# Output-layer attention scores moved to two float32r passes over a high/low split, with one split semaphore per attention and a resized SBUF reservation

A Trainium2 kernel in raw Bass, reviewed for correctness before it was run.

## The reference

~~~python
import numpy as np
import jax
import jax.numpy as jnp
def _softmax(x, axis=-1):
    return jax.nn.softmax(x, axis=axis)
def _gelu(x):
    return jax.nn.gelu(x, approximate=True)
def _silu(x):
    return jax.nn.silu(x)
def _sigmoid(x):
    return jax.nn.sigmoid(x)
def _layernorm(x, axis=-1, eps=1e-5):
    m = jnp.mean(x, axis=axis, keepdims=True)
    v = jnp.var(x, axis=axis, keepdims=True)
    return (x - m) / jnp.sqrt(v + eps)
def _scatter_add(tgt, idx, src, axis=0):
    return tgt.at[idx].add(src)
def _segment_sum(src, seg, n):
    return jax.ops.segment_sum(src, seg, n)
kernel_name = 'mk_adj_resnorm_d4_adj_512_6e130a'
def setup_inputs(seed: int = 0):
    np.random.seed(seed)
    _w = jnp.asarray
    def _rec_inputs():
        import jax
        import jax.numpy as jnp
        _gk = jax.random.key(seed)
        x = -0.000929 + 1 * jax.random.normal(jax.random.fold_in(_gk, 1), (128, 64, 512), jnp.float32)
        _a = jax.random.bernoulli(jax.random.fold_in(_gk, 2), 0.125, (64, 64))
        adj = _a.astype(jnp.int32)
        return x, adj
    x, adj = _rec_inputs()
    def _L0_gnn_setup():
        import jax, jax.numpy as jnp
        import numpy as np
        B, K, DIN, DOUT = (32, 64, 512, 512)
        key = jax.random.key(seed)
        k1, k2, k3, k4 = jax.random.split(key, 4)
        x = jax.random.normal(k1, (B, K, DIN), dtype=jnp.float32)
        adj = jax.random.randint(k2, (K, K), 0, 2, dtype=jnp.int32)
        W = jax.random.normal(k3, (DOUT, 2 * DIN), dtype=jnp.float32) * 0.02
        b = jax.random.normal(k4, (DOUT,), dtype=jnp.float32) * 0.02
        return {'x': x, 'adj': adj, 'W': W, 'b': b}
    _L0_gnn_all = _L0_gnn_setup()
    _L0_gnn_in = {k: v for k, v in _L0_gnn_all.items() if k in ('W', 'b', )}
    del _L0_gnn_all
    def _L1_gnn_setup():
        import jax, jax.numpy as jnp
        import numpy as np
        LEAKY_ALPHA = 0.01
        NEG_INF = -1000000000.0
        LN_EPS = 1e-05
        def _gat_heads(x, adj, W, a):
            O = W.shape[-1]
            Wh = jnp.einsum('bnf,hfo->bhno', x, W)
            f1 = jnp.einsum('bhno,ho->bhn', Wh, a[:, :O])
            f2 = jnp.einsum('bhno,ho->bhn', Wh, a[:, O:])
            e = f1[:, :, :, None] + f2[:, :, None, :]
            e = jnp.where(e > 0, e, LEAKY_ALPHA * e)
            e = jnp.where(adj[None, None] > 0, e, NEG_INF)
            attn = jax.nn.softmax(e, axis=-1)
            return jnp.einsum('bhnm,bhmo->bhno', attn, Wh)
        key = jax.random.key(seed)
        ks = jax.random.split(key, 10)
        B, N, F_in, F_hid, H, F_out, D_ff = (8, 2048, 512, 512, 4, 512, 512)
        s = 0.05
        return {'enc_inputs': jax.random.normal(ks[0], (B, N, F_in), jnp.float32), 'adj': jax.random.randint(ks[1], (N, N), 0, 2, jnp.int32), 'W_heads': jax.random.normal(ks[2], (H, F_in, F_hid), jnp.float32) * s, 'a_heads': jax.random.normal(ks[3], (H, 2 * F_hid), jnp.float32) * s, 'W_out': jax.random.normal(ks[4], (H * F_hid, F_out), jnp.float32) * s, 'a_out': jax.random.normal(ks[5], (2 * F_out,), jnp.float32) * s, 'w1': jax.random.normal(ks[6], (F_out, D_ff), jnp.float32) * s, 'b1': jnp.zeros((D_ff,), jnp.float32), 'w2': jax.random.normal(ks[7], (D_ff, F_out), jnp.float32) * s, 'b2': jnp.zeros((F_out,), jnp.float32), 'ln_gamma': jnp.ones((F_out,), jnp.float32), 'ln_beta': jnp.zeros((F_out,), jnp.float32)}
    _L1_gnn_all = _L1_gnn_setup()
    _L1_gnn_in = {k: v for k, v in _L1_gnn_all.items() if k in ('W_heads', 'a_heads', 'W_out', 'a_out', 'w1', 'b1', 'w2', 'b2', 'ln_gamma', 'ln_beta', )}
    del _L1_gnn_all
    def _L2_gnn_setup():
        import jax, jax.numpy as jnp
        import numpy as np
        B, N, D = (8, 2048, 512)
        NEG_SLOPE = 0.2
        key = jax.random.key(seed)
        k1, k2, k3, k4, k5 = jax.random.split(key, 5)
        x = jax.random.normal(k1, (B, N, D), dtype=jnp.float32)
        adj = jax.random.randint(k2, (N, N), 0, 2, dtype=jnp.int32)
        adj = jnp.maximum(adj, jnp.eye(N, dtype=jnp.int32))
        W = jax.random.normal(k3, (D, D), dtype=jnp.float32) * (1.0 / np.sqrt(D))
        a_src = jax.random.normal(k4, (D,), dtype=jnp.float32) * (1.0 / np.sqrt(D))
        a_dst = jax.random.normal(k5, (D,), dtype=jnp.float32) * (1.0 / np.sqrt(D))
        return {'x': x, 'adj': adj, 'W': W, 'a_src': a_src, 'a_dst': a_dst}
    _L2_gnn_all = _L2_gnn_setup()
    _L2_gnn_in = {k: v for k, v in _L2_gnn_all.items() if k in ('W', 'a_src', 'a_dst', )}
    del _L2_gnn_all
    def _L3_gnn_setup():
        import jax, jax.numpy as jnp
        import numpy as np
        B, N, D = (8, 2048, 512)
        NEG_SLOPE = 0.2
        key = jax.random.key(seed)
        k1, k2, k3, k4, k5 = jax.random.split(key, 5)
        x = jax.random.normal(k1, (B, N, D), dtype=jnp.float32)
        adj = jax.random.randint(k2, (N, N), 0, 2, dtype=jnp.int32)
        adj = jnp.maximum(adj, jnp.eye(N, dtype=jnp.int32))
        W = jax.random.normal(k3, (D, D), dtype=jnp.float32) * (1.0 / np.sqrt(D))
        a_src = jax.random.normal(k4, (D,), dtype=jnp.float32) * (1.0 / np.sqrt(D))
        a_dst = jax.random.normal(k5, (D,), dtype=jnp.float32) * (1.0 / np.sqrt(D))
        return {'x': x, 'adj': adj, 'W': W, 'a_src': a_src, 'a_dst': a_dst}
    _L3_gnn_all = _L3_gnn_setup()
    _L3_gnn_in = {k: v for k, v in _L3_gnn_all.items() if k in ('W', 'a_src', 'a_dst', )}
    del _L3_gnn_all
    return {
        "x": x,
        "adj": adj,
        "L0_gnn_W": _L0_gnn_in["W"],
        "L0_gnn_b": _L0_gnn_in["b"],
        "L1_gnn_W_heads": _L1_gnn_in["W_heads"],
        "L1_gnn_a_heads": _L1_gnn_in["a_heads"],
        "L1_gnn_W_out": _L1_gnn_in["W_out"],
        "L1_gnn_a_out": _L1_gnn_in["a_out"],
        "L1_gnn_w1": _L1_gnn_in["w1"],
        "L1_gnn_b1": _L1_gnn_in["b1"],
        "L1_gnn_w2": _L1_gnn_in["w2"],
        "L1_gnn_b2": _L1_gnn_in["b2"],
        "L1_gnn_ln_gamma": _L1_gnn_in["ln_gamma"],
        "L1_gnn_ln_beta": _L1_gnn_in["ln_beta"],
        "L2_gnn_W": _L2_gnn_in["W"],
        "L2_gnn_a_src": _L2_gnn_in["a_src"],
        "L2_gnn_a_dst": _L2_gnn_in["a_dst"],
        "L3_gnn_W": _L3_gnn_in["W"],
        "L3_gnn_a_src": _L3_gnn_in["a_src"],
        "L3_gnn_a_dst": _L3_gnn_in["a_dst"],
    }
def reference(x, adj, L0_gnn_W, L0_gnn_b, L1_gnn_W_heads, L1_gnn_a_heads, L1_gnn_W_out, L1_gnn_a_out, L1_gnn_w1, L1_gnn_b1, L1_gnn_w2, L1_gnn_b2, L1_gnn_ln_gamma, L1_gnn_ln_beta, L2_gnn_W, L2_gnn_a_src, L2_gnn_a_dst, L3_gnn_W, L3_gnn_a_src, L3_gnn_a_dst):
    import jax
    import jax.numpy as jnp
    def _L0_gnn_ref(x, adj, W, b):
        import jax, jax.numpy as jnp
        import numpy as np
        B, K, DIN, DOUT = (32, 64, 512, 512)
        Din = x.shape[-1]
        Wi, Wj = (W[:, :Din], W[:, Din:])
        mi = jnp.einsum('bkd,od->bko', x, Wi)
        mj = jnp.einsum('bkd,od->bko', x, Wj)
        a = adj.astype(x.dtype)
        deg = a.sum(axis=1)
        out = deg[None, :, None] * (mi + b) + jnp.einsum('ij,bjo->bio', a, mj)
        return out
    def _L1_gnn_ref(enc_inputs, adj, W_heads, a_heads, W_out, a_out, w1, b1, w2, b2, ln_gamma, ln_beta):
        import jax, jax.numpy as jnp
        import numpy as np
        LEAKY_ALPHA = 0.01
        NEG_INF = -1000000000.0
        LN_EPS = 1e-05
        def _gat_heads(x, adj, W, a):
            O = W.shape[-1]
            Wh = jnp.einsum('bnf,hfo->bhno', x, W)
            f1 = jnp.einsum('bhno,ho->bhn', Wh, a[:, :O])
            f2 = jnp.einsum('bhno,ho->bhn', Wh, a[:, O:])
            e = f1[:, :, :, None] + f2[:, :, None, :]
            e = jnp.where(e > 0, e, LEAKY_ALPHA * e)
            e = jnp.where(adj[None, None] > 0, e, NEG_INF)
            attn = jax.nn.softmax(e, axis=-1)
            return jnp.einsum('bhnm,bhmo->bhno', attn, Wh)
        B, N, _ = enc_inputs.shape
        h = jax.nn.elu(_gat_heads(enc_inputs, adj, W_heads, a_heads))
        h = jnp.transpose(h, (0, 2, 1, 3)).reshape(B, N, -1)
        out = _gat_heads(h, adj, W_out[None], a_out[None])[:, 0]
        out = jax.nn.elu(out)
        ffn = jnp.maximum(out @ w1 + b1, 0.0) @ w2 + b2
        y = ffn + out
        mu = jnp.mean(y, axis=-1, keepdims=True)
        var = jnp.var(y, axis=-1, keepdims=True)
        return (y - mu) / jnp.sqrt(var + LN_EPS) * ln_gamma + ln_beta
    def _L2_gnn_ref(x, adj, W, a_src, a_dst):
        import jax, jax.numpy as jnp
        import numpy as np
        B, N, D = (8, 2048, 512)
        NEG_SLOPE = 0.2
        Wh = jnp.einsum('bnd,de->bne', x, W)
        e_src = jnp.einsum('bnd,d->bn', Wh, a_src)
        e_dst = jnp.einsum('bnd,d->bn', Wh, a_dst)
        logits = e_src[:, :, None] + e_dst[:, None, :]
        logits = jnp.where(logits >= 0, logits, NEG_SLOPE * logits)
        mask = (adj == 0)[None, :, :]
        logits = jnp.where(mask, -jnp.inf, logits)
        attn = jax.nn.softmax(logits, axis=-1)
        attn = jnp.nan_to_num(attn, nan=0.0)
        out = jnp.einsum('bnm,bmd->bnd', attn, Wh)
        return out
    def _L3_gnn_ref(x, adj, W, a_src, a_dst):
        import jax, jax.numpy as jnp
        import numpy as np
        B, N, D = (8, 2048, 512)
        NEG_SLOPE = 0.2
        Wh = jnp.einsum('bnd,de->bne', x, W)
        e_src = jnp.einsum('bnd,d->bn', Wh, a_src)
        e_dst = jnp.einsum('bnd,d->bn', Wh, a_dst)
        logits = e_src[:, :, None] + e_dst[:, None, :]
        logits = jnp.where(logits >= 0, logits, NEG_SLOPE * logits)
        mask = (adj == 0)[None, :, :]
        logits = jnp.where(mask, -jnp.inf, logits)
        attn = jax.nn.softmax(logits, axis=-1)
        attn = jnp.nan_to_num(attn, nan=0.0)
        out = jnp.einsum('bnm,bmd->bnd', attn, Wh)
        return out
    x = _layernorm(x + _L0_gnn_ref(x, adj, L0_gnn_W, L0_gnn_b), axis=-1)
    x = _layernorm(x + _L1_gnn_ref(x, adj, L1_gnn_W_heads, L1_gnn_a_heads, L1_gnn_W_out, L1_gnn_a_out, L1_gnn_w1, L1_gnn_b1, L1_gnn_w2, L1_gnn_b2, L1_gnn_ln_gamma, L1_gnn_ln_beta), axis=-1)
    x = _layernorm(x + _L2_gnn_ref(x, adj, L2_gnn_W, L2_gnn_a_src, L2_gnn_a_dst), axis=-1)
    x = _layernorm(x + _L3_gnn_ref(x, adj, L3_gnn_W, L3_gnn_a_src, L3_gnn_a_dst), axis=-1)
    return x
_drawn_inputs = setup_inputs
def setup_inputs(seed=0):
    import zlib
    import numpy as np
    out = dict(_drawn_inputs(seed))
    spreads = {'L1_gnn_b1': (0.0, 0.1),
     'L1_gnn_b2': (0.0, 0.1),
     'L1_gnn_ln_gamma': (1.0, 0.2),
     'L1_gnn_ln_beta': (0.0, 0.1)}
    factors = {}
    for name, (base, spread) in spreads.items():
        noise = np.random.default_rng([zlib.crc32(name.encode()), seed]).standard_normal(out[name].shape)
        drawn = base * np.exp(spread * noise) if base else spread * noise
        out[name] = jnp.asarray(drawn.astype(out[name].dtype))
    for name, factor in factors.items():
        out[name] = (out[name] * factor).astype(out[name].dtype)
    return out
~~~

## The kernel before

This version passed the check below.

Parts that the change does not touch are left out, as marked.

~~~python
from contextlib import ExitStack
import concourse.bass as bass
from concourse import mybir
F32 = mybir.dt.float32
F32R = mybir.dt.float32r
I32 = mybir.dt.int32
ALU = mybir.AluOpType
ACT = mybir.ActivationFunctionType
AX_X = mybir.AxisListType.X
P = 128
D = 512
KC = D // P
NODES = 64
HEADS = 4
LN_EPS = 1e-5
SLOPE_L1 = 0.01
SLOPE_L23 = 0.2
MASKED_L1 = -1e9
MASKED_L23 = -3e38
def ge(eng, sem, value):
    if not isinstance(value, int) or value > 0:
        eng.wait_ge(sem, value)
def capped(n, most):
    return min(n, most) if isinstance(n, int) else n
def split_passes(hi_lhs, lo_lhs, hi_rhs, lo_rhs):
    return ((hi_lhs, hi_rhs), (hi_lhs, lo_rhs), (lo_lhs, hi_rhs))
def product(nc, out, lhs, rhs, chunks, first=True, last=True):
    n = len(chunks)
    for c, (kl, kr) in enumerate(chunks):
        passes = split_passes(lhs[0][:, kl, :], lhs[1][:, kl, :], rhs[0][:, kr, :], rhs[1][:, kr, :])
        for q, (a, b) in enumerate(passes):
            ins = nc.tensor.matmul(out, a, b, start=first and c == 0 and q == 0,
                                   stop=last and c == n - 1 and q == 2)
    return ins
class Attention:
    def __init__(self, nc, mem, ctx, name, heads, slope, scores_psum, turned_psum, mask=None, f_parts=1):
        def sb(n, shape, dt=F32):
            return mem.enter_context(nc.sbuf_tensor(f"{name}_{n}", shape, dt))
        def sem(n):
            return ctx.enter_context(nc.semaphore(f"{name}_{n}"))
        self.heads, self.slope, self.mask = heads, slope, mask
        self.f_parts = f_parts
        self.scores_psum = scores_psum
        self.turned_psum = turned_psum
        self.f = sb("f", [P, 2 * heads])
        self.diag = sb("diag", [P, heads, NODES])
        self.e1 = sb("e1", [P, heads, NODES])
        self.e2 = sb("e2", [P, heads, NODES])
        self.ex = sb("ex", [P, heads, NODES])
        self.peak = sb("peak", [P, heads])
        self.total = sb("total", [P, heads])
        self.inv = sb("inv", [P, heads])
        self.prob = sb("prob", [P, heads, 2, NODES])
        self.turned = sb("turned", [P, heads, P])
        self.pause = sb("pause", [P, 1])
        self.zeroed = sem("zeroed")
        self.f_ready, self.diag_ready, self.scores_done = sem("f_ready"), sem("diag_ready"), sem("scores_done")
        self.summed, self.leaky, self.masked = sem("summed"), sem("leaky"), sem("masked")
        self.peaked, self.exp_ready, self.inverted = sem("peaked"), sem("exp_ready"), sem("inverted")
        self.prob_ready, self.turned_done, self.turned_ready = (
            sem("prob_ready"), sem("turned_done"), sem("turned_ready"))
    def pool_zero(self, nc):
        nc.gpsimd.memset(self.turned[:], 0.0).then_inc(self.zeroed, 1)
    def pool_diag(self, nc, pool, t, i64):
        pool.wait_ge(self.f_ready, self.f_parts * t + (self.f_parts + 1) // 2)
        ge(pool, self.scores_done, t)
        shape = [P, self.heads, NODES]
        nc.gpsimd.tensor_tensor(self.diag[:], i64[:, None, :].to_broadcast(shape),
                                self.f[:, 0:self.heads, None].to_broadcast(shape),
                                ALU.mult).then_inc(self.diag_ready, 1)
    def pe_scores(self, nc, pe, t, same_graph):
        pe.wait_ge(self.diag_ready, t + 1)
        ge(pe, self.summed, t)
        nc.tensor.matmul(self.scores_psum, same_graph[:], self.diag[:].rearrange("p h j -> p (h j)"),
                         start=True, stop=True).then_inc(self.scores_done, 1)
    def dve_before_exp(self, nc, dve, t, fill):
        shape = [P, self.heads, NODES]
        dve.wait_ge(self.scores_done, t + 1)
        dve.wait_ge(self.f_ready, self.f_parts * (t + 1))
        ge(dve, self.exp_ready, t)
        nc.vector.tensor_tensor(self.e1[:], self.scores_psum.rearrange("p (h j) -> p h j", h=self.heads),
                                self.f[:, self.heads:, None].to_broadcast(shape), ALU.add
                                ).then_inc(self.summed, 1)
        dve.wait_ge(self.summed, t + 1)
        nc.vector.scalar_tensor_tensor(self.e2[:], self.e1[:], self.slope, self.e1[:], ALU.mult, ALU.max
                                       ).then_inc(self.leaky, 1)
        dve.wait_ge(self.leaky, t + 1)
        nc.vector.memset(self.pause[:], 0.0)
        nc.vector.copy_predicated(self.e2[:], self.mask[:, None, :].to_broadcast(shape),
                                  fill[:, 0:1, None].to_broadcast(shape)).then_inc(self.masked, 1)
        dve.wait_ge(self.masked, t + 1)
        nc.vector.tensor_reduce(self.peak[:], self.e2[:], AX_X, ALU.max, negate=True
                                ).then_inc(self.peaked, 1)
    def act_exp(self, nc, act, t):
# ... lines 95 to 103 left out
    def pool_prob(self, nc, pool, t):
# ... lines 105 to 107 left out
        for g in range(2):
            ins = nc.gpsimd.tensor_tensor(self.prob[:, :, g, :], self.ex[:],
                                          self.inv[:, :, None].to_broadcast([P, self.heads, NODES]), ALU.mult)
        ins.then_inc(self.prob_ready, 1)
    def pe_turn(self, nc, pe, t, ident):
        pe.wait_ge(self.prob_ready, t + 1)
        ge(pe, self.turned_ready, 2 * t)
        for h in range(self.heads):
            ins = nc.tensor.transpose(self.turned_psum[:, h, :],
                                      self.prob[:, h, :, :].rearrange("p g j -> p (g j)"), ident[:])
        ins.then_inc(self.turned_done, 1)
# ... lines 119 to 125 left out
class HeadAttention:
    def __init__(self, nc, mem, ctx, name, kept, diag, ones, mask):
        def sb(n, shape, dt=F32):
            return mem.enter_context(nc.sbuf_tensor(f"{name}_{n}", shape, dt))
        def sem(n):
            return ctx.enter_context(nc.semaphore(f"{name}_{n}"))
        self.mask = mask
        self.scores_psum = self.turned_psum = self.prob = None
        self.shape = [P, HEADS, NODES]
        self.f = sb("f", [P, 2, 2 * HEADS])
        self.diag, self.ones = diag[:], ones
        self.e1, self.ex = kept[:, 2], kept[:, 3]
        self.f_halves = sb("f_halves", [P, 2 * HEADS], F32R)
        self.peak = sb("peak", [P, HEADS])
        self.total = sb("total", [P, HEADS])
        self.inv = sb("inv", [P, HEADS])
        self.turned = sb("turned", [P, 2, HEADS, NODES])
        self.pause = sb("pause", [P, 1])
        self.f_ready = [sem("f_ready0"), sem("f_ready1")]
        self.f_hi_made, self.f_lo_made = sem("f_hi_made"), sem("f_lo_made")
        self.diag_ready, self.scores_done = sem("diag_ready"), sem("scores_done")
        self.summed, self.leaky, self.masked = sem("summed"), sem("leaky"), sem("masked")
        self.peaked, self.shifted, self.exp_ready = sem("peaked"), sem("shifted"), sem("exp_ready")
        self.totalled, self.inverted, self.prob_ready = sem("totalled"), sem("inverted"), sem("prob_ready")
        self.turned_done, self.turned_ready = sem("turned_done"), sem("turned_ready")
    def pool_diag(self, nc, pool, t, p, j, i64):
        pool.wait_ge(self.f_ready[j], 8 * p + HEADS)
        ge(pool, self.scores_done, t)
        hi, lo = self.f_halves[:, 0:HEADS], self.f_halves[:, HEADS:2 * HEADS]
        nc.gpsimd.tensor_tensor(hi, self.f[:, j, 0:HEADS], self.ones[:, 0:HEADS], ALU.mult
                                ).then_inc(self.f_hi_made, 1)
        pool.wait_ge(self.f_hi_made, t + 1)
        nc.gpsimd.tensor_tensor(lo, self.f[:, j, 0:HEADS], hi.bitcast(F32), ALU.subtract
                                ).then_inc(self.f_lo_made, 1)
        pool.wait_ge(self.f_lo_made, t + 1)
        shape = [P, 2 * HEADS, NODES]
        nc.gpsimd.tensor_tensor(self.diag, i64[:, None, :].to_broadcast(shape),
                                self.f_halves[:, :, None].bitcast(F32).to_broadcast(shape),
                                ALU.mult).then_inc(self.diag_ready, 1)
    def pe_scores(self, nc, pe, t, same_graph):
        pe.wait_ge(self.diag_ready, t + 1)
        ge(pe, self.summed, t)
        for half in range(2):
            ins = nc.tensor.matmul(self.scores_psum, same_graph[:].bitcast(F32R),
                                   self.diag[:, half * HEADS:(half + 1) * HEADS, :].rearrange("p h j -> p (h j)"),
                                   start=half == 0, stop=half == 1)
        ins.then_inc(self.scores_done, 1)
    def dve_before_exp(self, nc, dve, t, p, j, fill):
        dve.wait_ge(self.scores_done, t + 1)
        dve.wait_ge(self.f_ready[j], 8 * p + 2 * HEADS)
        ge(dve, self.exp_ready, t)
        nc.vector.tensor_tensor(self.e1, self.scores_psum.rearrange("p (h j) -> p h j", h=HEADS),
                                self.f[:, j, HEADS:, None].to_broadcast(self.shape), ALU.add
                                ).then_inc(self.summed, 1)
        dve.wait_ge(self.summed, t + 1)
        nc.vector.scalar_tensor_tensor(self.e1, self.e1, SLOPE_L1, self.e1, ALU.mult, ALU.max
                                       ).then_inc(self.leaky, 1)
        dve.wait_ge(self.leaky, t + 1)
        nc.vector.memset(self.pause[:], 0.0)
        nc.vector.copy_predicated(self.e1, self.mask[:, None, :].to_broadcast(self.shape),
                                  fill[:, 0:1, None].to_broadcast(self.shape)).then_inc(self.masked, 1)
        dve.wait_ge(self.masked, t + 1)
        nc.vector.reduce_max(self.peak[:], self.e1, AX_X).then_inc(self.peaked, 1)
        dve.wait_ge(self.peaked, t + 1)
        nc.vector.tensor_tensor(self.e1, self.e1, self.peak[:, :, None].to_broadcast(self.shape),
                                ALU.subtract).then_inc(self.shifted, 1)
    def act_exp(self, nc, act, t):
        act.wait_ge(self.shifted, t + 1)
# ... lines 194 to 222 left out
class Norm:
    def __init__(self, nc, ctx, name, shifted=False):
        def sb(n, shape):
            return ctx.enter_context(nc.sbuf_tensor(f"{name}_{n}", shape, F32))
        def sem(n):
            return ctx.enter_context(nc.semaphore(f"{name}_{n}"))
# ... lines 229 to 262 left out
class SlotAttention:
    def __init__(self, nc, ctx, name, slot, cols, scores_psum, turned_psum):
        def sem(n):
            return ctx.enter_context(nc.semaphore(f"{name}_{n}"))
# ... lines 267 to 298 left out
class SlotNorm:
    def __init__(self, nc, ctx, name, cols, shifted=False):
        def sem(n):
            return ctx.enter_context(nc.semaphore(f"{name}_{n}"))
# ... lines 303 to 318 left out
    def pool_rstd(self, nc, pool, t, used, consts):
# ... lines 320 to 327 left out
        if self.shifted:
            pool.wait_ge(self.rstd_ready, t + 1)
            pool.wait_ge(self.less_ready, t + 1)
            nc.gpsimd.tensor_tensor(self.shift, self.less, self.rstd, ALU.mult).then_inc(self.shift_ready, 1)
def gnn_stack_kernel(nc, x, x_turned, adj, W0T, b0, Wh, ah, Wo, ao, w1, b1, w2, b2, gamma, beta,
                     W2, a2s, a2d, W3, a3s, a3d, out):
    B, N, _ = x.shape
    T = B * N // P
    x_rows = x.rearrange("b n d -> (b n) d")
    out_rows = out.rearrange("b n d -> (b n) d")
    x1_rows = nc.dram_tensor("x1_scratch", (B * N, D), F32).ap()
    att_rows = nc.dram_tensor("att_scratch", (T * P, D), F32).ap()
    v_rows = nc.dram_tensor("v_scratch", (2, (HEADS + 2) * D), F32).ap()
    att_hi_rows = nc.dram_tensor("att_hi_scratch", (T * P, D), F32).ap()
    att_lo_rows = nc.dram_tensor("att_lo_scratch", (T * P, D), F32).ap()
# ... lines 343 to 346 left out
    with ExitStack() as top:
        def sb(n, shape, dt=F32):
            return top.enter_context(nc.sbuf_tensor(n, shape, dt))
        def sem(n):
            return top.enter_context(nc.semaphore(n))
        NQ = 2 * HEADS * KC
# ... lines 353 to 355 left out
        VB = (HEADS + 2) * KC
# ... lines 357 to 364 left out
        with ExitStack() as brief:
            w_first = brief.enter_context(nc.sbuf_tensor("w_first", [P, KC, D], F32))
# ... lines 367 to 371 left out
        NV = 2 * HEADS
        TR = 2
        kept = w_first[:, TR:KC, :].rearrange("p a (b h n) -> p (a b) h n", b=2, h=HEADS)
        at = HeadAttention(nc, top, top, "ah", kept, diag_halves, ones, mask1)
        with ExitStack() as brief:
            brief.enter_context(nc.sbuf_tensor("below_w0_more", [P, 2 * NQ - KC, D], F32))
            w0_more = brief.enter_context(nc.sbuf_tensor("w0_more", [P, KC, D], F32))
        big_hi = held.enter_context(nc.sbuf_tensor("big_hi", [P, NQ, D], F32R))
        big_lo = held.enter_context(nc.sbuf_tensor("big_lo", [P, NQ, D], F32R))
# ... lines 381 to 383 left out
        with ExitStack() as ctx:
            def sb(n, shape, dt=F32):
                return ctx.enter_context(nc.sbuf_tensor(n, shape, dt))
            def sem(n):
                return ctx.enter_context(nc.semaphore(n))
            XR, UN = 2, 4
            GROUP = 2 * KC
            WP = 2
# ... lines 392 to 410 left out
            wj_psum = ctx.enter_context(nc.psum_tensor("wj_psum", [P, D], F32))
            wi_psum = [ctx.enter_context(nc.psum_tensor(f"wi_psum{b}", [P, D], F32)) for b in range(2)]
            nb_psum = [ctx.enter_context(nc.psum_tensor(f"nb_psum{b}", [P, D], F32)) for b in range(2)]
            junk = ctx.enter_context(nc.psum_tensor("junk0", [P, D], F32))
            early_turn = ctx.enter_context(nc.psum_tensor("early_turn", [P, KC, P], F32))
            early_scores = ctx.enter_context(nc.psum_tensor("early_scores", [P, D], F32))
# ... lines 417 to 423 left out
            DOTS = 2 * (HEADS + 2) * KC
# ... lines 425 to 511 left out
            def _(pool):
                nc.gpsimd.memset(ident[:], 0.0).then_inc(zeros_set, 1)
                nc.gpsimd.memset(i64[:], 0.0).then_inc(zeros_set, 1)
                nc.gpsimd.memset(adj_bd, 0.0).then_inc(zeros_set, 1)
                nc.gpsimd.memset(same_graph[:], 0.0).then_inc(zeros_set, 1)
                for k, value in enumerate((LN_EPS, -0.5, -1.0)):
                    nc.gpsimd.memset(norm_consts[:, k:k + 1], value).then_inc(consts_set, 1)
                nc.gpsimd.memset(fill1[:], MASKED_L1).then_inc(consts_set, 1)
                nc.gpsimd.memset(ones[:], 1.0).then_inc(consts_set, 1)
                pool.wait_ge(zeros_set, 4)
                for g in range(2):
                    r = slice(g * NODES, (g + 1) * NODES)
                    pool.wait_ge(zeros_set, 4 + g)
                    nc.gpsimd.memset(same_graph[r, r], 1.0).then_inc(consts_set, 1)
                    pool.wait_ge(consts_set, 6 + g)
                    nc.gpsimd.affine_select(out=i64[:], in_=i64[:], compare_op=ALU.not_equal, fill=1.0,
# ... lines 528 to 587 left out
            def _(act):
# ... lines 589 to 595 left out
                def x_hi(t, b):
                    act.wait_ge(turned_loaded[b], count(t, b))
                    ge(act, wi_done, t - 1)
                    nc.scalar.copy(xT[b][0][:], xf[b][:]).then_inc(xT_hi_ready, 1)
                def step(t, b, more=True):
                    if more:
                        x_hi(t + 1, 1 - b)
# ... lines 603 to 645 left out
            def _(dve):
# ... lines 647 to 650 left out
                nc.vector.reduce_sum(deg[:], adj_f, AX_X).then_inc(setup_step, 1)
                nc.vector.tensor_scalar(mask1[:], adj_f, 0.0, None, ALU.is_le).then_inc(setup_step, 1)
                nc.vector.tensor_scalar(bias23[:], adj_f, 0.0, MASKED_L23, ALU.is_equal, ALU.mult
                                        ).then_inc(setup_step, 1)
                nc.vector.tensor_scalar(zero_f, adj_f, 0.0, None, ALU.is_equal).then_inc(setup_step, 1)
                for g in range(2):
                    r = slice(g * NODES, (g + 1) * NODES)
# ... lines 658 to 660 left out
                dve.wait_ge(setup_step, 5)
                nc.vector.tensor_scalar(gate[:], none[:], -1.0, 1.0, ALU.mult, ALU.add).then_inc(setup_step, 1)
                dve.wait_ge(bd_turned, 1)
                nc.vector.tensor_copy(adj_T[:], nb_psum[1][:, 0:P]).then_inc(adj_T_ready, 1)
# ... lines 665 to 668 left out
                for k in range(2 * KC // WP):
                    first = (k * WP + KC) % (2 * KC)
                    dve.wait_ge(w0_hi_ready, k + 1)
                    nc.vector.tensor_tensor(w0[1][:, first:first + WP, :], w0f[k],
                                            w0[0][:, first:first + WP, :].bitcast(F32),
                                            ALU.subtract).then_inc(w0_lo_ready, 1)
                    if k == 0:
                        x_lo(0, 0)
                    if k == 1:
                        dve.wait_ge(b0_loaded, 16)
                        nc.vector.tensor_scalar(db[:], db[:], deg[:], None, ALU.mult).then_inc(setup_step, 1)
                def keep_f(i):
                    p, j = i // 2, i % 2
# ... lines 682 to 737 left out
            def _(pe):
                def products(t, r):
# ... lines 740 to 758 left out
                    nc.tensor.matmul(nb_psum[b][:], adj_T[:], wj[0][:], start=True, stop=False)
                    nc.tensor.matmul(nb_psum[b][:], adj_T[:], wj[1][:], start=False, stop=True).then_inc(nb_done, 1)
                pe.wait_ge(consts_set, 8)
                pe.wait_ge(bd_ready, 2)
                nc.tensor.transpose(nb_psum[1][:, 0:P], adj_bd, ident[:]).then_inc(bd_turned, 1)
                pe.wait_ge(adj_T_ready, 1)
                for r in range(UN):
# ... lines 766 to 806 left out
        with ExitStack() as ctx:
            early = ExitStack()
            def sb(n, shape, dt=F32):
                return early.enter_context(nc.sbuf_tensor(n, shape, dt))
            def sem(n):
                return ctx.enter_context(nc.semaphore(n))
            def pb(n, shape):
                return ctx.enter_context(nc.psum_tensor(n, shape, F32))
            PAIRS = T // 2
            EARLY = 4
            TAIL = 5 * D + 2 * KC
# ... lines 818 to 827 left out
            BLK = 32
# ... lines 829 to 837 left out
            SO, SH, ST = NODES, P, 3 * P
            at.prob = sb("ah_prob", [P, HEADS, 2, NODES])
            at.scores_psum = smallp[:, SH:SH + HEADS * NODES]
            at.turned_psum = shared[:].rearrange("p (h n) -> p h n", h=HEADS)
            ao_ = Attention(nc, early, ctx, "ao", 1, SLOPE_L1, smallp[:, SO:SO + NODES],
# ... lines 843 to 857 left out
            R = 4
            early.close()
            held.close()
            def late(n, shape, dt=F32):
                return ctx.enter_context(nc.sbuf_tensor(n, shape, dt))
            w_hi = late("w_hi", [P, 4 * KC, D], F32R)
            attS = [(late("att_hi0", [P, KC, 2 * P], F32R), late("att_lo0", [P, KC, 2 * P], F32R))]
            stage = [w_first, late("w_second", [P, KC, D])]
            h1, still_first = late("h1", [P, D]), late("still_first", [P, D])
            h1T_hi0, g3_terms = late("h1T_hi0", [P, KC, 2 * P], F32R), late("g3_terms", [P, 2, D])
            h1T = [(h1T_hi0, late("h1T_lo0", [P, KC, 2 * P], F32R))]
            w_lo = late("w_lo", [P, 4 * KC, D], F32R)
            att = [late(f"att{b}", [P, D]) for b in range(2)]
            x1 = [late(f"x1r{b}", [P, D]) for b in range(2)]
            x1b, y, z1 = late("x1b", [P, D]), late("y", [P, D]), late("z1", [P, D])
            x2 = [late(f"x2_{r}", [P, D]) for r in range(R)]
            cols = late("cols", [P, D])
            x3 = [late(f"x3_{r}", [P, D]) for r in range(R)]
            res, gamma_row, beta_row = late("res", [P, D]), late("gamma_row", [P, D]), late("beta_row", [P, D])
            h1T.append((late("h1T_hi1", [P, KC, 2 * P], F32R), late("h1T_lo1", [P, KC, 2 * P], F32R)))
            g2_agg = (late("g2_agg_hi", [P, KC, P], F32R), late("g2_agg_lo", [P, KC, P], F32R))
            g3_rows = late("g3_v_row", [P, 2, D])
            attS.append((late("att_hi1", [P, KC, 2 * P], F32R), late("att_lo1", [P, KC, 2 * P], F32R)))
            g3_agg = (late("g3_agg_hi", [P, KC, P], F32R), late("g3_agg_lo", [P, KC, P], F32R))
            g3_z = late("g3_z", [P, D])
            still_layer1 = late("still_layer1", [P, TAIL])
            g2_rows, g2_terms, g2_z = late("g2_v_row", [P, 2, D]), late("g2_terms", [P, 2, D]), late("g2_z", [P, D])
            late("still_rows", [P, 2 * D])
            g2_own, g3_own = late("g2_own", [P, D]), late("g3_own", [P, D])
            still_out, b1_col = late("still_out", [P, 552]), late("b1_col", [P, KC])
            bank_b = hp[0]
            agg_2, agg_3 = (bank.rearrange("p (c n) -> p c n", c=KC) for bank in (agg[:, 0, :], shared[:]))
            small_2, small_3 = agg[:, 1, :], smallp[:]
            n_y = SlotNorm(nc, ctx, "ny", cols[:, 0:64])
            n_1 = SlotNorm(nc, ctx, "n1", cols[:, 64:128], shifted=True)
            class Gat:
                def __init__(self, name, q, agg, small, sums, own, at, rows, terms, aggS, z):
                    self.q, self.agg, self.sums = q, agg, sums
                    self.att = SlotAttention(nc, ctx, name, own, cols[:, at:at + 64], small[:, 0:NODES],
                                             small[:, NODES:NODES + P].rearrange("p (h n) -> p h n", h=1))
                    self.norm = SlotNorm(nc, ctx, name + "_n", cols[:, at + 64:at + 128], shifted=True)
                    self.v_row, self.terms, self.aggS, self.z = rows, terms, aggS, z
                    self.agg_done, self.agg_hi_ready, self.agg_lo_ready = (
                        sem(name + "_agg_done"), sem(name + "_agg_hi_ready"), sem(name + "_agg_lo_ready"))
                    self.sums_done, self.z_ready, self.x_ready = (
# ... lines 903 to 956 left out
            def _(sp):
# ... lines 958 to 966 left out
                sp.dma_start(ao_row[:], ao.partition_broadcast(P).rearrange("p (k o) -> p k o", o=D)
                             ).then_inc(a_loaded, 16)
                sp.dma_start(b2_col[:], b2.rearrange("(c p) -> p c", p=P), allow_slow_non_contiguous=True).then_inc(cols_loaded, 16)
                sp.dma_start(b1_col[:], b1.rearrange("(c p) -> p c", p=P), allow_slow_non_contiguous=True).then_inc(cols_loaded, 16)
                def load_dots(t):
                    sp.wait_ge(terms_ready, NV * (t - EARLY))
# ... lines 973 to 1083 left out
            def _(pool):
                nc.gpsimd.sem_clear(layer0_sems)
                ao_.pool_zero(nc)
                def products_of(t, p, j, ks):
                    for k in ks:
# ... lines 1089 to 1094 left out
                        elif not isinstance(t, int) or t > EARLY:
                            ge(pool, at.f_ready[1 - j], NV * (p - 1 + j) + NV + k - TR + 1)
                        nc.gpsimd.tensor_tensor(terms[:, k % TR, :], xd[:], v_row[:, k, :], ALU.mult
                                                ).then_inc(terms_ready, 1)
                def split_att(s, j):
                    pool.wait_ge(att_hi_made, s + 1)
                    nc.gpsimd.tensor_tensor(who[j][:].bitcast(F32R), attT[:], att_hi[:].bitcast(F32), ALU.subtract
                                            ).then_inc(att_lo_made, 1)
                    if isinstance(s, int) and s == 0:
                        pool.wait_ge(cols_loaded, 32)
                    pool.wait_ge(att_lo_made, s + 1)
                    nc.gpsimd.tensor_tensor(attT[:].rearrange("p (c n) -> p c n", c=KC),
                                            attT[:].rearrange("p (c n) -> p c n", c=KC),
                                            b2_col[:, :, None].to_broadcast([P, KC, P]), ALU.add
                                            ).then_inc(att_b2_made, 1)
                def step(p):
                    m = p - 1
                    if pair(p + 1):
                        if later(p):
                            products_of(2 * p + 3, p + 1, 1, range(2, 4))
                        at.pool_prob(nc, pool, 2 * p + 2)
                        if later(p):
                            products_of(2 * p + 3, p + 1, 1, range(4, 5))
                    if pair(p - 2):
                        split_att(2 * (p - 2) + 1, 1)
                    if pair(p + 1):
                        if later(p):
                            products_of(2 * p + 3, p + 1, 1, range(5, 6))
                        at.pool_diag(nc, pool, 2 * p + 3, p + 1, 1, i64)
                        if later(p):
                            products_of(2 * p + 3, p + 1, 1, range(6, 7))
                    if pair(m):
                        ao_.pool_diag(nc, pool, 2 * m, i64)
                    if pair(p + 1):
                        if later(p):
                            products_of(2 * p + 3, p + 1, 1, range(7, NV))
                    if fresh(p + 2):
                        products_of(2 * p + 4, p + 2, 0, range(0, 2))
                    if pair(m):
                        ao_.pool_prob(nc, pool, 2 * m)
                    if pair(p + 1):
                        at.pool_prob(nc, pool, 2 * p + 3)
                    if fresh(p + 2):
                        products_of(2 * p + 4, p + 2, 0, range(2, 3))
                    if pair(m):
                        ao_.pool_diag(nc, pool, 2 * m + 1, i64)
                    if fresh(p + 2):
                        products_of(2 * p + 4, p + 2, 0, range(3, 6))
                    if pair(p + 2):
                        at.pool_diag(nc, pool, 2 * p + 4, p + 2, 0, i64)
                    if pair(m):
                        ao_.pool_prob(nc, pool, 2 * m + 1)
                    if fresh(p + 2):
                        products_of(2 * p + 4, p + 2, 0, range(6, NV))
                    if pair(m):
                        split_att(2 * m, 0)
                    if pair(p + 2):
                        products_of(2 * p + 5, p + 2, 1, range(0, 2))
                at.pool_diag(nc, pool, 2, 1, 0, i64)
                run(pool, step, first=0)
                def products3(g, t, k, x, ready):
# ... lines 1156 to 1158 left out
                    ge(pool, g.att.f_ready, 2 * t + k - 1)
                    nc.gpsimd.tensor_tensor(g.terms[:, k, :], x, g.v_row[:, k, :], ALU.mult
                                            ).then_inc(g.terms_ready, 1)
                def diag3(g, t):
                    pool.wait_ge(g.att.f_ready, 2 * t + 1)
                    ge(pool, g.att.scores_done, t)
                    nc.gpsimd.tensor_tensor(g.att.diag[:, 0, :], i64[:],
                                            g.att.f[:, 0:1].to_broadcast([P, NODES]), ALU.mult
                                            ).then_inc(g.att.diag_ready, 1)
                def shift_x1(n, r):
# ... lines 1169 to 1184 left out
                    if live(n, 1):
                        for k in range(2):
                            products3(g2, n - 1, k, x2[(r - 1) % R][:], x2_ready)
                        diag3(g2, n - 1)
                    if live(n, 3):
                        for k in range(2):
                            products3(g3, n - 3, k, x3[(r - 3) % R][:], g2.x_ready)
                    if isinstance(n, int) and n == 2:
                        split_att(T - 1, 1)
                m = PAIRS - 1
                split_att(2 * m - 1, 1)
                g2.att.pool_zero(nc)
                pool.wait_ge(h_done, 8 * PAIRS)
                pool.wait_ge(at.turned_done, T)
                g3.att.pool_zero(nc)
                ao_.pool_diag(nc, pool, 2 * m, i64)
                ao_.pool_prob(nc, pool, 2 * m)
                ao_.pool_diag(nc, pool, 2 * m + 1, i64)
                pool.wait_ge(rows_loaded, 32)
                shift_x1(0, 0)
                ao_.pool_prob(nc, pool, 2 * m + 1)
                n_y.pool_rstd(nc, pool, 0, z1_ready, norm_consts)
                n_1.pool_rstd(nc, pool, 0, x2_ready, norm_consts)
                for k in range(2):
                    products3(g2, 0, k, x2[0][:], x2_ready)
                diag3(g2, 0)
                shift_x1(1, 1)
                split_att(2 * m, 0)
                pool.wait_ge(wo_done, 8 * PAIRS)
                run3(pool, step3)
            @block.scalar
            def _(act):
                def dots(t, p, j, ks):
# ... lines 1218 to 1503 left out
            def _(dve):
                def y_lo(p, q, j, side):
                    dve.wait_ge(y_hi_ready, 2 * (4 * p + 2 * q + j) + side + 1)
                    own = slice(j * P, (j + 1) * P)
                    nc.vector.tensor_tensor(
                        yT[1][:, side, :, own].rearrange("p c (g n) -> p g c n", g=2),
                        agg[:].rearrange("p g (h c n) -> p h g c n", h=2, c=KC)[:, side],
                        yT[0][:, side, :, own].bitcast(F32).rearrange("p c (g n) -> p g c n", g=2),
                        ALU.subtract).then_inc(y_lo_ready, 1)
                def elu(k, half):
                    dve.wait_ge(ex_ready, 2 * k + half + 1)
# ... lines 1515 to 1519 left out
                def h_lo(k, half):
                    dve.wait_ge(hT_hi_ready, 2 * k + half + 1)
                    own = slice(2 * half, 2 * half + 2)
                    nc.vector.tensor_tensor(hT[1][:, own, :].rearrange("p c n -> p (c n)"), ex[half][:],
                                            hT[0][:, own, :].bitcast(F32).rearrange("p c n -> p (c n)"),
                                            ALU.subtract).then_inc(hT_lo_ready, 1)
                def out_f(s, j, junk=junk, fresh_junk=False):
                    dve.wait_ge(who_ready, s + 1)
# ... lines 1528 to 1535 left out
                    nc.vector.tensor_tensor_reduce(
                        out=junk, in0=who[j][:], in1=ao_row[:, 0, :], scale=1.0, scalar=0.0,
                        op0=ALU.mult, op1=ALU.add, accum_out=ao_.f[:, 1:2]).then_inc(fo_part, 1)
                    dve.wait_ge(fo_part, s + 1)
                    nc.vector.tensor_tensor_reduce(
                        out=junk, in0=who[j][:], in1=ao_row[:, 1, :], scale=1.0, scalar=0.0,
                        op0=ALU.mult, op1=ALU.add, accum_out=ao_.f[:, 0:1]).then_inc(ao_.f_ready, 1)
                def out_elu(s):
                    dve.wait_ge(exo_ready, s + 1)
# ... lines 1545 to 1642 left out
                def scores(g, t):
                    a = g.att
                    dve.wait_ge(a.scores_done, t + 1)
                    dve.wait_ge(a.f_ready, 2 * t + 2)
                    nc.vector.scalar_tensor_tensor(a.e1[:, 0, :], a.scores_psum, a.f[:, 1:2], bias23[:],
# ... lines 1648 to 1667 left out
                def after_exp(g, t):
# ... lines 1669 to 1672 left out
                    dve.wait_ge(a.inverted, t + 1)
                    nc.vector.tensor_scalar(a.inv[:], a.inv[:], gate[:], None, ALU.mult).then_inc(a.gated, 1)
                def h1_lo(i, r):
                    _, own, b = halves(i, r)
                    dve.wait_ge(h1T_hi_ready, i + 1)
                    nc.vector.tensor_tensor(h1T[b][1][:, own, :].rearrange("p c n -> p (c n)"), h1[:],
                                            h1T[b][0][:, own, :].bitcast(F32).rearrange("p c n -> p (c n)"),
                                            ALU.subtract).then_inc(h1T_lo_ready, 1)
                def first_norm(t, r):
                    dve.wait_ge(y_done, t + 1)
# ... lines 1683 to 1689 left out
                    nc.vector.scalar_tensor_tensor(y[:], y[:], n_y.mv[:, 0:1], gamma_row[:],
                                                   ALU.subtract, ALU.mult).then_inc(scaled, 1)
                def second_norm(t):
                    dve.wait_ge(scaled, t + 1)
                    dve.wait_ge(n_y.rstd_ready, t + 1)
                    dve.wait_ge(x1b_ready, t + 1)
                    ge(dve, x2_ready, t)
                    nc.vector.scalar_tensor_tensor(z1[:], y[:], n_y.rstd, x1b[:], ALU.mult, ALU.add).then_inc(z1_ready, 1)
                    dve.wait_ge(z1_ready, t + 1)
                    n_1.dve_stats(nc, dve, t, z1[:])
# ... lines 1700 to 1771 left out
            def _(pe):
# ... lines 1773 to 1912 left out
                def spread(g, t):
                    pe.wait_ge(g.att.diag_ready, t + 1)
                    ge(pe, g.att.turned_ready, 2 * t)
                    nc.tensor.matmul(g.att.scores_psum, same_graph[:], g.att.diag[:, 0, :],
                                     start=True, stop=True).then_inc(g.att.scores_done, 1)
                def first_half(i, r, bank=hp[1]):
                    first, _, b = halves(i, r)
# ... lines 1920 to 2014 left out
_INS = ['x', 'adj', 'L0_gnn_W', 'L0_gnn_b', 'L1_gnn_W_heads', 'L1_gnn_a_heads', 'L1_gnn_W_out', 'L1_gnn_a_out',
        'L1_gnn_w1', 'L1_gnn_b1', 'L1_gnn_w2', 'L1_gnn_b2', 'L1_gnn_ln_gamma', 'L1_gnn_ln_beta',
        'L2_gnn_W', 'L2_gnn_a_src', 'L2_gnn_a_dst', 'L3_gnn_W', 'L3_gnn_a_src', 'L3_gnn_a_dst']
def kernel(**inputs):
# ... lines 2019 to 2024 left out
    for name in _INS:
# ... lines 2026 to 2030 left out
        args.append(nc.dram_tensor(f"in_{name}", a.shape, _mybir.dt.from_np(a.dtype), kind="ExternalInput").ap())
        if name == 'x':
# ... lines 2033 to 2036 left out
            args.append(nc.dram_tensor("in_x_turned", turned.shape, _mybir.dt.from_np(turned.dtype),
                                       kind="ExternalInput").ap())
    shape = inputs['x'].shape
    out = nc.dram_tensor("out_0", shape, _mybir.dt.float32, kind="ExternalOutput").ap()
# ... lines 2041 to 2044 left out
~~~

## The change

The single-head attention `ao_` broadcast its per-node term through a plain fp32 matmul against `same_graph`. It now follows the four-head attention: GpSimd rounds `f` to float32r, keeps the remainder, spreads both halves on a diagonal, and the PE sums two float32r matmuls in PSUM. Both classes now count the two split steps on one semaphore, `f_made`, so the total number of semaphores stays the same. The reservation `still_out` grows so that the later layout still keeps clear of the enlarged `ao_` buffers.

~~~diff
--- before.py
+++ after.py
@@ -42,9 +42,10 @@
         self.f_parts = f_parts
         self.scores_psum = scores_psum
         self.turned_psum = turned_psum
         self.f = sb("f", [P, 2 * heads])
-        self.diag = sb("diag", [P, heads, NODES])
+        self.f_halves = sb("f_halves", [P, 2], F32R)
+        self.diag = sb("diag", [P, 2, NODES], F32R)
         self.e1 = sb("e1", [P, heads, NODES])
         self.e2 = sb("e2", [P, heads, NODES])
         self.ex = sb("ex", [P, heads, NODES])
         self.peak = sb("peak", [P, heads])
@@ -53,27 +54,35 @@
         self.prob = sb("prob", [P, heads, 2, NODES])
         self.turned = sb("turned", [P, heads, P])
         self.pause = sb("pause", [P, 1])
         self.zeroed = sem("zeroed")
+        self.f_made = sem("f_made")
         self.f_ready, self.diag_ready, self.scores_done = sem("f_ready"), sem("diag_ready"), sem("scores_done")
         self.summed, self.leaky, self.masked = sem("summed"), sem("leaky"), sem("masked")
         self.peaked, self.exp_ready, self.inverted = sem("peaked"), sem("exp_ready"), sem("inverted")
         self.prob_ready, self.turned_done, self.turned_ready = (
             sem("prob_ready"), sem("turned_done"), sem("turned_ready"))
     def pool_zero(self, nc):
         nc.gpsimd.memset(self.turned[:], 0.0).then_inc(self.zeroed, 1)
-    def pool_diag(self, nc, pool, t, i64):
+    def pool_diag(self, nc, pool, t, i64, ones):
         pool.wait_ge(self.f_ready, self.f_parts * t + (self.f_parts + 1) // 2)
         ge(pool, self.scores_done, t)
-        shape = [P, self.heads, NODES]
+        hi, lo = self.f_halves[:, 0:1], self.f_halves[:, 1:2]
+        nc.gpsimd.tensor_tensor(hi, self.f[:, 0:1], ones[:, 0:1], ALU.mult).then_inc(self.f_made, 1)
+        pool.wait_ge(self.f_made, 2 * t + 1)
+        nc.gpsimd.tensor_tensor(lo, self.f[:, 0:1], hi.bitcast(F32), ALU.subtract).then_inc(self.f_made, 1)
+        pool.wait_ge(self.f_made, 2 * t + 2)
+        shape = [P, 2, NODES]
         nc.gpsimd.tensor_tensor(self.diag[:], i64[:, None, :].to_broadcast(shape),
-                                self.f[:, 0:self.heads, None].to_broadcast(shape),
+                                self.f_halves[:, :, None].bitcast(F32).to_broadcast(shape),
                                 ALU.mult).then_inc(self.diag_ready, 1)
     def pe_scores(self, nc, pe, t, same_graph):
         pe.wait_ge(self.diag_ready, t + 1)
         ge(pe, self.summed, t)
-        nc.tensor.matmul(self.scores_psum, same_graph[:], self.diag[:].rearrange("p h j -> p (h j)"),
-                         start=True, stop=True).then_inc(self.scores_done, 1)
+        for half in range(2):
+            ins = nc.tensor.matmul(self.scores_psum, same_graph[:].bitcast(F32R), self.diag[:, half, :],
+                                   start=half == 0, stop=half == 1)
+        ins.then_inc(self.scores_done, 1)
     def dve_before_exp(self, nc, dve, t, fill):
         shape = [P, self.heads, NODES]
         dve.wait_ge(self.scores_done, t + 1)
         dve.wait_ge(self.f_ready, self.f_parts * (t + 1))
@@ -141,9 +150,9 @@
         self.inv = sb("inv", [P, HEADS])
         self.turned = sb("turned", [P, 2, HEADS, NODES])
         self.pause = sb("pause", [P, 1])
         self.f_ready = [sem("f_ready0"), sem("f_ready1")]
-        self.f_hi_made, self.f_lo_made = sem("f_hi_made"), sem("f_lo_made")
+        self.f_made = sem("f_made")
         self.diag_ready, self.scores_done = sem("diag_ready"), sem("scores_done")
         self.summed, self.leaky, self.masked = sem("summed"), sem("leaky"), sem("masked")
         self.peaked, self.shifted, self.exp_ready = sem("peaked"), sem("shifted"), sem("exp_ready")
         self.totalled, self.inverted, self.prob_ready = sem("totalled"), sem("inverted"), sem("prob_ready")
@@ -152,13 +161,13 @@
         pool.wait_ge(self.f_ready[j], 8 * p + HEADS)
         ge(pool, self.scores_done, t)
         hi, lo = self.f_halves[:, 0:HEADS], self.f_halves[:, HEADS:2 * HEADS]
         nc.gpsimd.tensor_tensor(hi, self.f[:, j, 0:HEADS], self.ones[:, 0:HEADS], ALU.mult
-                                ).then_inc(self.f_hi_made, 1)
-        pool.wait_ge(self.f_hi_made, t + 1)
+                                ).then_inc(self.f_made, 1)
+        pool.wait_ge(self.f_made, 2 * t + 1)
         nc.gpsimd.tensor_tensor(lo, self.f[:, j, 0:HEADS], hi.bitcast(F32), ALU.subtract
-                                ).then_inc(self.f_lo_made, 1)
-        pool.wait_ge(self.f_lo_made, t + 1)
+                                ).then_inc(self.f_made, 1)
+        pool.wait_ge(self.f_made, 2 * t + 2)
         shape = [P, 2 * HEADS, NODES]
         nc.gpsimd.tensor_tensor(self.diag, i64[:, None, :].to_broadcast(shape),
                                 self.f_halves[:, :, None].bitcast(F32).to_broadcast(shape),
                                 ALU.mult).then_inc(self.diag_ready, 1)
@@ -883,9 +892,9 @@
             still_layer1 = late("still_layer1", [P, TAIL])
             g2_rows, g2_terms, g2_z = late("g2_v_row", [P, 2, D]), late("g2_terms", [P, 2, D]), late("g2_z", [P, D])
             late("still_rows", [P, 2 * D])
             g2_own, g3_own = late("g2_own", [P, D]), late("g3_own", [P, D])
-            still_out, b1_col = late("still_out", [P, 552]), late("b1_col", [P, KC])
+            still_out, b1_col = late("still_out", [P, 624]), late("b1_col", [P, KC])
             bank_b = hp[0]
             agg_2, agg_3 = (bank.rearrange("p (c n) -> p c n", c=KC) for bank in (agg[:, 0, :], shared[:]))
             small_2, small_3 = agg[:, 1, :], smallp[:]
             n_y = SlotNorm(nc, ctx, "ny", cols[:, 0:64])
@@ -1123,9 +1132,9 @@
                         at.pool_diag(nc, pool, 2 * p + 3, p + 1, 1, i64)
                         if later(p):
                             products_of(2 * p + 3, p + 1, 1, range(6, 7))
                     if pair(m):
-                        ao_.pool_diag(nc, pool, 2 * m, i64)
+                        ao_.pool_diag(nc, pool, 2 * m, i64, ones)
                     if pair(p + 1):
                         if later(p):
                             products_of(2 * p + 3, p + 1, 1, range(7, NV))
                     if fresh(p + 2):
@@ -1136,9 +1145,9 @@
                         at.pool_prob(nc, pool, 2 * p + 3)
                     if fresh(p + 2):
                         products_of(2 * p + 4, p + 2, 0, range(2, 3))
                     if pair(m):
-                        ao_.pool_diag(nc, pool, 2 * m + 1, i64)
+                        ao_.pool_diag(nc, pool, 2 * m + 1, i64, ones)
                     if fresh(p + 2):
                         products_of(2 * p + 4, p + 2, 0, range(3, 6))
                     if pair(p + 2):
                         at.pool_diag(nc, pool, 2 * p + 4, p + 2, 0, i64)
@@ -1196,11 +1205,11 @@
                 g2.att.pool_zero(nc)
                 pool.wait_ge(h_done, 8 * PAIRS)
                 pool.wait_ge(at.turned_done, T)
                 g3.att.pool_zero(nc)
-                ao_.pool_diag(nc, pool, 2 * m, i64)
+                ao_.pool_diag(nc, pool, 2 * m, i64, ones)
                 ao_.pool_prob(nc, pool, 2 * m)
-                ao_.pool_diag(nc, pool, 2 * m + 1, i64)
+                ao_.pool_diag(nc, pool, 2 * m + 1, i64, ones)
                 pool.wait_ge(rows_loaded, 32)
                 shift_x1(0, 0)
                 ao_.pool_prob(nc, pool, 2 * m + 1)
                 n_y.pool_rstd(nc, pool, 0, z1_ready, norm_consts)
~~~

## The check

The check is the build for the chip, then a run in the instruction-level simulator with its race detector on. The run must end, and the outputs must be finite and agree with the reference within bounds. The ways it can end:

A. it passes
B. a data race: two accesses to the same memory (SBUF, PSUM or DRAM) that nothing orders, a PSUM bank conflict among them
C. a semaphore race: a wait that different increments can meet, or an increment or clear that is not ordered with a wait and can change what the wait sees
D. deadlock or hang: instructions wait on each other for ever, whether the build finds the cycle, the simulator stops, or the run times out
E. NaN or inf turns up in an output or on the way
F. wrong values: finite, but they differ from the reference by more than the check allows
G. a read of memory that was never written or still holds another tile's data, or an access out of bounds
H. the build refuses the kernel: no space, an operand or instruction that the hardware rules do not allow, or a check of the builder such as low-precision accumulation
I. the chip stops the program with an error

## The review, before the run

**SBUF overlay, the riskiest part.** The `late` tensors overlay closed `early` ones, and `b1_col` is loaded by SP while `ao_` still runs.
- With 32-byte padding, the old `ao_` buffers take five small ones (160 B), four of 256 B, and `prob` and `turned` at 512 B each. That is 2208 B, or 552 floats, exactly the old `still_out`. So `ao_` ends the early region.
- The new version adds 32 B for `f_halves` and 256 B for `diag`, giving 2496 B or 624 floats. `[P, 624]` matches, and `b1_col` lands just past `pause`.
- `g2_own` and `g3_own` lie before `still_out` and do not move.

**SBUF capacity.** The late tensors sum to about 199,168 B per partition, 288 B more than before. The Trainium skill's SBUF page gives about 208 KiB usable, which leaves about 13.8 KB for the top-level tensors. `diag_halves` plausibly lies inside the `w_first` region, since `e1` and `ex` start at `kept[:, 2]`. The top level is then about 13.1 KB, which fits, but some declarations are not shown.

**`f_made` counts.** Each `pool_diag` increments twice, with `wait_ge(self.f_made, 2 * t + 1)` between the steps and `2 * t + 2` before the spread.
- Entering trip t the count is 2t. Only the hi write can reach 2t+1, and only the lo write can reach 2t+2.
- All increments and waits sit on Pool, in order, so no other increment can satisfy a wait.
- The old `t + 1` waits already needed every t once and in order. For `ao_` the trips are 2m and 2m+1, with the last pair in the tail.
- The maximum is 2T = 128. `at` drops one semaphore and `ao_` gains one.

**`f` and `f_halves`.**
- `out_f` writes `f[:, 0:1]` last and then raises `f_ready`. Pool waits for that before the hi step.
- Hi and lo finish before the spread is issued, so an existing guard on `diag_ready` or `scores_done` against overwriting `f` still covers them.
- The next trip's hi write waits on `ge(pool, self.scores_done, t)`. That follows PE's wait on `diag_ready`, so the previous spread has finished reading `f_halves`.

**`diag`.** Pool waits for `scores_done`, which is now raised by the second matmul. PE matmuls complete in order, so both reads are finished. All 128 columns are written on every trip.

**PSUM.**
- `ao_` scores use `smallp[:, 64:128]`, and `at` scores use columns 128 to 383 of the same bank.
- `start=half == 0` clears the bank's written bits, and half 1 must then accumulate on the columns half 0 wrote. The two matmuls are adjacent in PE order, so no other `start` can intervene.
- The `at` group is likewise adjacent and is never open at that moment. The old single matmul also cleared the bank.
- No wait before or after the pair was removed. Engine order on the bank is as before, with the increment on the last write.

**Types and shapes.**
- `ones[:, 0:1]` comes from a top-level tensor that `at` already reads. All four `ao_.pool_diag` calls pass it.
- The float32r output, the `bitcast(F32)` reads and `same_graph[:].bitcast(F32R)` repeat forms that `HeadAttention` already builds with.
- The moving operand has 64 columns into a `[P, 64]` output. Dropping the `heads` dimension is right because `ao_` has one head.

**Numerics.** Each output column receives one nonzero term per half, multiplied by 1.0, so scores are hi + lo. At most the rounding of the remainder is lost. The layer's wider scores already pass this way.

**Deadlock.** The new waits are Pool on its own earlier instructions, so they add no cross-engine edge.

**Least trust:** the SBUF total, 288 B larger in a tightly packed layout whose top-level part is not fully shown. After that comes the shared `smallp` bank.

A 88%, B 3%, C 1%, D 1%, E 0.5%, F 2%, G 1%, H 3%, I 0.5%

Forecast: A.

## The result

The version passed the check.

## An earlier try

An earlier version of this change failed with a data race:

~~~text
RaceCondition: Single-core race (core 0)
WRITE(b1_col) without proper synchronization with prior op WRITE(ao_turned) which is Pool instruction #446, but this WRITE is only synchronized with Pool instructions through #445. The current op is SDMA packets on HWDGE queue of SP (qSPDynamicHW) engines 0,1,2,3,4,5,6,7,8,9,10,11,12,13,14,15 (#183 on engine 0).
Prior Instruction I-3949 :  PL Memset out=[dt.float32@ao_turned_set:[[128, 128], [1, 128]]] mode=Const constant=0  update:S[ao_zeroed]++1
Current Instruction I-3430 :  SP DMACopy out=[dt.float32@b1_col_set:[[4, 128], [1, 4], [1, 1]]] in=[dt.float32@in_L1_gnn_b1_set:[[1, 128], [128, 4], [1, 1]]] queue=qSPDynamicHW mode=Copy oob_is_err=True cce_op=AluOpType.bypass single_packet=False ant_dge_precooked=True  update:S[cols_loaded]+=16
~~~

From that version to this one:

~~~diff
--- before.py
+++ after.py
@@ -887,19 +887,19 @@
             g2_agg = (late("g2_agg_hi", [P, KC, P], F32R), late("g2_agg_lo", [P, KC, P], F32R))
             g3_rows = late("g3_v_row", [P, 2, D])
             attS.append((late("att_hi1", [P, KC, 2 * P], F32R), late("att_lo1", [P, KC, 2 * P], F32R)))
             g3_agg = (late("g3_agg_hi", [P, KC, P], F32R), late("g3_agg_lo", [P, KC, P], F32R))
             g3_z = late("g3_z", [P, D])
             still_layer1 = late("still_layer1", [P, TAIL])
             g2_rows, g2_terms, g2_z = late("g2_v_row", [P, 2, D]), late("g2_terms", [P, 2, D]), late("g2_z", [P, D])
             late("still_rows", [P, 2 * D])
             g2_own, g3_own = late("g2_own", [P, D]), late("g3_own", [P, D])
-            still_out, b1_col = late("still_out", [P, 552]), late("b1_col", [P, KC])
+            still_out, b1_col = late("still_out", [P, 624]), late("b1_col", [P, KC])
             bank_b = hp[0]
             agg_2, agg_3 = (bank.rearrange("p (c n) -> p c n", c=KC) for bank in (agg[:, 0, :], shared[:]))
             small_2, small_3 = agg[:, 1, :], smallp[:]
             n_y = SlotNorm(nc, ctx, "ny", cols[:, 0:64])
             n_1 = SlotNorm(nc, ctx, "n1", cols[:, 64:128], shifted=True)
             class Gat:
                 def __init__(self, name, q, agg, small, sums, own, at, rows, terms, aggS, z):
                     self.q, self.agg, self.sums = q, agg, sums
                     self.att = SlotAttention(nc, ctx, name, own, cols[:, at:at + 64], small[:, 0:NODES],
~~~

## Why

The place that decides this change is the SBUF overlay, and the earlier try tests it directly. The `late` tensors are placed after `early.close()`, so they share addresses with the buffers of `ao_`. SP fills `b1_col` near the start of its stream, while `ao_` is still live, so `b1_col` must lie past every `ao_` buffer.

Count `ao_` in the order of `__init__`, with each buffer padded to 32 B per partition:
- `f` and `f_halves` take 32 B each, and `diag` takes 512 B.
- `e1`, `e2` and `ex` take 256 B each, and `peak`, `total` and `inv` take 32 B each. That brings the offset to 1440.
- `prob` covers 1440 to 1952, `turned` 1952 to 2464, and `pause` 2464 to 2496.

Without the new buffers the same sum gives 2208 B, which is the old `[P, 552]`. In the earlier try `still_out` kept that size. `b1_col` then began at 2208, inside `turned`. The tool named that pair: "WRITE(b1_col) without proper synchronization with prior op WRITE(ao_turned)". The prior write is the memset in `pool_zero`. With `late("still_out", [P, 624])`, `b1_col` begins at 2496, just past `pause`. Nothing else differs between the two versions, so this reservation is what cured the race.

Counting only the wider `diag` and forgetting `f_halves` would give 616 floats, or 2464 B. That puts `b1_col` on `pause`, which the DVE clears each trip (not run).

The shared semaphore holds because each `pool_diag` raises `f_made` twice. It waits for `2 * t + 1` before the remainder and `2 * t + 2` before the spread. Entering trip t the count is 2t, so only the hi write can meet the first wait and only the lo write the second. Had the waits stayed at `t + 1`, at t = 1 the wait for 2 would already be met by trip 0, and it would no longer order the remainder's read of `hi` after the hi write (not run).

`f_halves` and `diag` are safe to reuse because of `ge(pool, self.scores_done, t)`. PE raises `scores_done` only after `pe.wait_ge(self.diag_ready, t + 1)` and after its last score matmul. The previous spread has therefore finished reading `f_halves`, and both matmuls have finished reading `diag`. Raising `scores_done` on the first half would have let the DVE read a partial sum and Pool overwrite `diag` early (not run).

In PSUM, half 0 has `start=half == 0` and half 1 adds onto it. The Trainium skill's PSUM page says a first matmul clears the written bits of its whole bank over the quadrants it writes. The `ao_` and `at` scores share `smallp`, so what matters for this pair is that PE issues the two halves with nothing between them. The loop does that.

The numbers hold because `same_graph` and `i64` contain only 0 and 1. Each score then gets the rounded `f` plus its remainder, itself rounded to float32r. `HeadAttention` already used this scheme.

The evidence does not settle how much error margin remains. Nor does it settle how much SBUF is free: the 288 extra bytes fitted, but the top-level part is not fully printed. The 32 B padding, and the start of `still_out` where `ao_` starts, are inferred from the exact match with 552; the tensor the race report names is consistent with both.

## On a chip

What is lost when GpSimd rounds the remainder to float32r, and how the PE treats both halves on silicon, rest on the simulator's model; nothing shown measures either on a chip. The Trainium skill's GPSIMD page says consecutive Pool instructions do not synchronise the cores, but here each core reads its own partitions and `f_made` waits stand between the steps.

## The review in hindsight

The review was right, and it put the deciding place first. Its step was the byte count: 2208 B equals the old 552 floats, the new `f_halves` and the wider `diag` add 288 B, and 2496 B is 624 floats, so `b1_col` "lands just past `pause`". The earlier try confirms it. With 552 kept, the same layout puts `b1_col` inside `turned`, the tensor the race report names.

The 32-byte padding was stated without a source. Its support was that it reproduced 552 exactly, a match the review printed.

The closing choice for least trust, total SBUF space, was reasonable given the lines left out. The earlier failure shows that the offset of `b1_col` was the half of the same layout that had gone wrong. The `f_made` count, the reuse guards of `f_halves` and `diag`, and the adjacent PSUM pair were each closed with a printed line.

## What to carry to other kernels

When a buffer grows in a region that later tensors overlay by position, recompute the offset of every later tensor that is written while the old owner is live, padding included. A filler sized by a bare number has to move with the buffers it stands for: here one left at 552 gave a race between a DMA load and a memset, and 624 cured it. When two steps share one semaphore, check that the count on entering trip t lies below the first wait of that trip, and that the second wait cannot be met before the second step's increment.
